# A change to a kernel

A Trainium2 kernel in raw Bass. Each change is traced through the code before it is run; then its result is given, and at the end why.

## The inputs

From the reference program:

~~~python
kernel_name = 'mk_conv_preact_d2_conv_nhwc64_85dc10'
_drawn_inputs = setup_inputs
def setup_inputs(seed: int = 0):
    np.random.seed(seed)
    _w = jnp.asarray
    def _rec_inputs():
        import jax
        import jax.numpy as jnp
        _gk = jax.random.key(seed)
        x = -0.000125 + 0.9999 * jax.random.normal(jax.random.fold_in(_gk, 1), (8, 256, 256, 64), jnp.float32)
        return x
    x = _rec_inputs()
    def _L0_conv_setup():
        import jax, jax.numpy as jnp
        import numpy as np
        MODES = 16
        DIMS = 2
        WIDTH = 64
        key = jax.random.key(seed)
        k1, k2, k3, k4 = jax.random.split(key, 4)
        scale = 1.0 / (np.sqrt(2.0) * WIDTH * WIDTH)
        bound = np.sqrt(1.0 / WIDTH)
        x = jax.random.normal(k1, (8, 256, 256, WIDTH), dtype=jnp.float32)
        conv = scale * jax.random.normal(k2, (2, MODES, MODES, WIDTH, WIDTH), dtype=jnp.float32)
        skip_kernel = jax.random.uniform(k3, (WIDTH, WIDTH), minval=-bound, maxval=bound, dtype=jnp.float32)
        skip_bias = jax.random.uniform(k4, (WIDTH,), minval=-bound, maxval=bound, dtype=jnp.float32)
        return {'x': x, 'conv': conv, 'skip_kernel': skip_kernel, 'skip_bias': skip_bias}
    _L0_conv_all = _L0_conv_setup()
    _L0_conv_in = {k: v for k, v in _L0_conv_all.items() if k in ('conv', 'skip_kernel', 'skip_bias', )}
    del _L0_conv_all
    def _L1_conv_setup():
        import jax, jax.numpy as jnp
        import numpy as np
        def _complex_matmul_2d(a, w):
            wr, wi = (w[..., 0], w[..., 1])
            ar, ai = (jnp.real(a), jnp.imag(a))
            out_r = jnp.einsum('bixy,ioxy->boxy', ar, wr) - jnp.einsum('bixy,ioxy->boxy', ai, wi)
            out_i = jnp.einsum('bixy,ioxy->boxy', ai, wr) + jnp.einsum('bixy,ioxy->boxy', ar, wi)
            return out_r + 1j * out_i
        key = jax.random.key(seed)
        ks = jax.random.split(key, 5)
        B, M, N, C, NM = (16, 256, 256, 64, 32)
        x = jax.random.normal(ks[0], (B, M, N, C), dtype=jnp.float32)
        fw_scale = 1.0 / (C * C) ** 0.5 * 0.5
        fw1 = jax.random.normal(ks[1], (C, C, NM, NM, 2), dtype=jnp.float32) * fw_scale
        fw2 = jax.random.normal(ks[2], (C, C, NM, NM, 2), dtype=jnp.float32) * fw_scale
        W = jax.random.normal(ks[3], (C, C), dtype=jnp.float32) * (1.0 / C ** 0.5)
        b = jnp.zeros((C,), dtype=jnp.float32)
        return {'x': x, 'fw1': fw1, 'fw2': fw2, 'W': W, 'b': b}
    _L1_conv_all = _L1_conv_setup()
    _L1_conv_in = {k: v for k, v in _L1_conv_all.items() if k in ('fw1', 'fw2', 'W', 'b', )}
    del _L1_conv_all
    return {
        "x": x,
        "L0_conv_conv": _L0_conv_in["conv"],
        "L0_conv_skip_kernel": _L0_conv_in["skip_kernel"],
        "L0_conv_skip_bias": _L0_conv_in["skip_bias"],
        "L1_conv_fw1": _L1_conv_in["fw1"],
        "L1_conv_fw2": _L1_conv_in["fw2"],
        "L1_conv_W": _L1_conv_in["W"],
        "L1_conv_b": _L1_conv_in["b"],
    }
def setup_inputs(seed=0):
    import zlib
    import numpy as np
    out = dict(_drawn_inputs(seed))
    spreads = {'L1_conv_b': (0.0, 0.1)}
    factors = {'L0_conv_conv': 200.0, 'L1_conv_fw1': 200.0, 'L1_conv_fw2': 200.0, 'L1_conv_W': 200.0}
    for name, (base, spread) in spreads.items():
        noise = np.random.default_rng([zlib.crc32(name.encode()), seed]).standard_normal(out[name].shape)
        drawn = base * np.exp(spread * noise) if base else spread * noise
        out[name] = jnp.asarray(drawn.astype(out[name].dtype))
    for name, factor in factors.items():
        out[name] = (out[name] * factor).astype(out[name].dtype)
    return out
~~~

## The kernel

This version passes the check below. Parts that the changes do not touch are left out, as marked.

~~~python
from contextlib import ExitStack
import numpy as np
import concourse.bass as bass
from concourse import mybir
F32 = mybir.dt.float32
F16 = mybir.dt.float16
ALU = mybir.AluOpType
ACT = mybir.ActivationFunctionType
AX = mybir.AxisListType
N = 256
C = 64
P = 128
HALVES = N // P
K0 = 16
K1 = 32
EPS = 1e-5
CW = 16
QUADS = 4
ROW_W = 8
TURN_C = 4
COLUMN_K = 8
KC = 4
OH = C // 2
class Memory:
    def __init__(self, nc):
        self.nc, self.stack = nc, ExitStack()
    def sb(self, name, shape, dt=F32):
        return self.stack.enter_context(self.nc.sbuf_tensor(name, shape, dt))
    def ps(self, name, shape, dt=F32):
        return self.stack.enter_context(self.nc.psum_tensor(name, shape, dt))
    def sem(self, name):
        return self.stack.enter_context(self.nc.semaphore(name))
# ... lines 33 to 36 left out
def load_constants(nc, pairs):
    with Memory(nc) as m:
        landed = m.sem("constants_landed")
        with nc.Block() as block:
            @block.sync
            def _(sp):
# ... lines 43 to 56 stand in the diff
        column_ps = [m.ps(f"column_ps{i}", [P, COLUMN_K, C]) for i in range(2)]
        landed = [[m.sem(f"stage_landed{s}_{i}") for i in range(QUADS)] for s in range(2)]
# ... lines 59 to 65 left out
        turn_taken = [m.sem("turn_taken_act"), m.sem("turn_taken_dve")]
        columns_ready = m.sem("columns_ready")
# ... lines 68 to 80 stand in the diff
                image(2 * n + 1, 1, True, False)
                image(2 * n + 2, 0, True, False)
            image(B - 1, 1, True, True)
        @block.sync
        def _(sp):
            with sp.Fori(0, B) as b:
                for t in range(STEPS):
                    for i in range(QUADS):
                        hh, blk = divmod(i, 2)
                        sp.wait_ge(low, (b * STEPS + t) * QUADS + i + 1)
# ... lines 91 to 97 left out
        def _(act):
# ... lines 99 to 103 left out
            def take_rows(b, parity, t, lag):
# ... lines 105 to 108 left out
                nc.scalar.activation(rows[parity][:, :, j:j + ROW_W], row_ps[0][:, :, :].rearrange("p w c -> p c w"),
                                     ACT.Copy).then_inc(rows_taken[0], 1)
            def take_turn(b, s):
# ... lines 112 to 115 left out
                nc.scalar.activation(turned[:, :, c:c + TURN_C], turn_ps[0][:, :, :].rearrange("p c n -> p n c"),
                                     ACT.Copy).then_inc(turn_taken[0], 1)
            def take_columns(b):
# ... lines 119 to 135 stand in the diff
                    nb, nt = next_step(b, t)
# ... lines 137 to 146 left out
                    if lag and 2 * t + 1 < TURN_STEPS:
                        take_turn(b - 1, 2 * t + 1)
# ... lines 149 to 167 stand in the diff
            dve.sem_inc(gram_taken, 1)
            dve.sem_inc(modes_taken, 2)
            for i in range(2):
                dve.sem_inc(rows_taken[i], 1)
                dve.sem_inc(turn_taken[i], 1)
            dve.sem_inc(parts_used, 2)
            dve.sem_inc(columns_ready, 1)
            for i in range(2):
                dve.sem_inc(columns_taken[i], 1)
# ... lines 177 to 188 left out
            def take_turn(b, s):
# ... lines 190 to 193 left out
                nc.vector.tensor_copy(turned[:, :, c:c + TURN_C],
                                      turn_ps[1][:, :, :].rearrange("p c n -> p n c")).then_inc(turn_taken[1], 1)
# ... lines 196 to 199 left out
            def take_columns(b):
# ... lines 201 to 210 stand in the diff
                    ahead = not (last and t + 1 == STEPS)
# ... lines 212 to 223 left out
                    if lag and 2 * t + 1 < TURN_STEPS:
                        take_turn(b - 1, 2 * t + 1)
# ... lines 226 to 232 stand in the diff
            take_gram(B - 1)
# ... lines 234 to 240 stand in the diff
                pe.wait_ge(rows_taken[half], b * STEPS + t + 1)
# ... lines 242 to 310 left out
            pe.sem_inc(turn_ready, 2 * TURN_STEPS)
# ... lines 312 to 319 left out
def fw_slot(weights, f):
# ... lines 321 to 333 stand in the diff
        means = m.sb("means", [P, 2, B])
# ... lines 335 to 359 stand in the diff
        sums_ready = m.sem("sums_ready")
        means_ready = m.sem("means_ready")
# ... lines 362 to 373 stand in the diff
        U_ready = m.sem("U_ready")
        U_taken = m.sem("U_taken")
# ... lines 376 to 379 left out
        plane_taken = m.sem("plane_taken")
# ... lines 381 to 404 stand in the diff
                for r in range(2):
                    sp.dma_start(
# ... lines 407 to 412 stand in the diff
            for g in range(2):
                for first, row, plane in ((0, 0, g), (1, K0, g + 1)):
                    sp.wait_ge(plane_split, 2 * (plane + 1))
                    for part in range(2):
                        sp.dma_start(planes_d[:, :, part, g, row:row + K0 - first, :].rearrange("b y k c -> b y (k c)"),
# ... lines 418 to 458 stand in the diff
                    act.wait_ge(plane_ready, t + 1)
# ... lines 460 to 466 stand in the diff
            def step(ins):
# ... lines 468 to 487 stand in the diff
            for b in range(B):
                ins = nc.vector.tensor_tensor(scratch[:, b, :], products[:, b, :], w["eye_twice"][:, :], ALU.mult)
# ... lines 490 to 510 stand in the diff
            for d in range(2):
                rows = slice(d * C, (d + 1) * C)
                ins = nc.vector.scalar_tensor_tensor(out=mixed_in[rows, 0, d, :], in0=shift[rows, :], scalar=float(N),
# ... lines 514 to 527 stand in the diff
            for t in range(BANKS):
                for n in pieces_of(t):
                    dve.wait_ge(xm_high, n + 1)
                    v = xm_parts[n % 2]
# ... lines 532 to 564 stand in the diff
            step(nc.vector.tensor_tensor(flat(S_real), flat(S_real), flat(S_weighted), ALU.mult))
# ... lines 566 to 590 stand in the diff
            nc.tensor.matmul(ps_small[0:C, 64:64 + B], w["skip"][0:C, :], shift[0:C, :],
                             start=True, stop=True).then_inc(const_ready, 1)
            pe.wait_ge(A_ready, 1)
            for b in range(B):
                last = nc.tensor.matmul(ps_products[0:C, b * C:(b + 1) * C], products[0:C, b, :], A[0:C, b, :],
# ... lines 596 to 610 stand in the diff
                k = t * MB // MC
                if t * MB % MC == 0:
                    pe.wait_ge(weights_landed[k % 2], 32 * (k // 2 + 1))
# ... lines 614 to 621 stand in the diff
                    if j == MB - 1:
# ... lines 623 to 628 left out
            for b in range(B):
                last = nc.tensor.matmul(ps_small[0:C, 128 + b:129 + b], scratch[0:C, b, :], w["ones"][0:C, 0:1],
                                        start=True, stop=True)
            last.then_inc(square_ready, 1)
            pe.wait_ge(S_ready, 1)
            for t in range(6):
# ... lines 635 to 648 stand in the diff
COS_0, SIN_0 = ROWS_1, ROWS_1 + K0
ROWS = ROWS_1 + 2 * K0 - 1
# ... lines 651 to 657 left out
PARTS_IN = 8
def relay_part(copy, D, by_channel, n):
    part = slice(n * C // PARTS_IN, (n + 1) * C // PARTS_IN)
    v = by_channel[:, part, :]
    for dst, src in ((v[:, :, S1], D[:, SIN_1:ROWS_1, part]), (v[:, :, C1_AGAIN], D[:, COS_1 + 1:SIN_1, part]),
                     (v[:, :, C0], D[:, COS_0:SIN_0, part]), (v[:, :, S0], D[:, SIN_0:ROWS, part])):
        copy(dst, src.rearrange("p k c -> p c k"))
    copy(v[:, :, C1_FIRST], D[:, COS_1, part])
# ... lines 666 to 672 stand in the diff
    PASSES = C // OH
# ... lines 674 to 677 left out
    BANKS = 4
# ... lines 679 to 703 left out
    def flush_at(step):
        done = [number[k] + 1 for k in project_at(step)]
        return [blk for blk in range(K1 // FLUSH + 1) if rows_done(blk) in done]
# ... lines 707 to 713 stand in the diff
        out = [m.sb(f"project_out{i}", [P, 2, 2, 2, 2, FLUSH, C], F16) for i in range(2)]
# ... lines 715 to 718 left out
        ps = [m.ps(f"mix_ps{i}", [P, MG, 2, OH]) for i in range(BANKS)]
        ps_turn = [m.ps(f"mix_turn_ps{i}", [P, MG // 2, P]) for i in range(2)]
        ps_out = [m.ps(f"project_ps{i}", [P, 2, 2, 2, C]) for i in range(2)]
        landed = [m.sem(f"fw_landed{i}") for i in range(SL)]
# ... lines 723 to 740 left out
        def load(eng, f, n):
            chunk, part = divmod(n, PASSES)
            if n >= SL:
                eng.wait_ge(ready, (n - SL + 1) * KC)
            eng.dma_start(fw_slot(weights[n % SL], f), fw_chunk(fw[f], x_of(f, chunk * KC) * 2 * K1, part)
                          ).then_inc(landed[n % SL], 16)
        def row_pieces(blk, h):
            first, end = rows_of(blk)[0], rows_of(blk)[-1] + 1
# ... lines 749 to 752 left out
        def store(eng, blk, h, signal):
            eng.wait_ge(out_high, rows_done(blk))
            eng.wait_ge(out_low, rows_done(blk))
            rows, places = row_pieces(blk, h)
# ... lines 757 to 761 left out
        def stores_of(i):
# ... lines 763 to 771 stand in the diff
                if step % KC == KC - 1 and step // KC + SL < LOADS:
                    load(sp, 0, step // KC + SL)
            for i in range(2):
                sp.wait_ge(stored[i], stores_of(i))
        @block.gpsimd
        def _(pool):
            def place(slot):
                f = slot % KC % 2
                half = slice(f * C, (f + 1) * C)
# ... lines 781 to 790 left out
        def _(act):
            def take_turn(slot):
                for i in range(2):
                    act.wait_ge(turn_ready, 2 * slot + i + 1)
                    if i == 0:
                        before = slot - KC if slot % KC else slot - 2 * KC
                        if before >= 0:
                            act.wait_ge(out_ready, max(number[k] for k in range(K1 + 1) for f in terms(k)
                                                       if slot_of(f, k) == before) + 1)
                    y0 = i * MG // 2
                    nc.scalar.activation(
                        turned(slot)[:, :, :, :, :].rearrange("p f r b (j g) -> p (f r b) j g", g=MG)[:, :, :, y0:y0 + MG // 2],
                        ps_turn[i][:, :, :].rearrange("p g (j n) -> p n j g", j=4), ACT.Copy).then_inc(turn_taken, 1)
            def take_high(k):
# ... lines 805 to 808 left out
                act.wait_ge(out_ready, number[k] + 1)
# ... lines 810 to 817 stand in the diff
                for blk in flush_at(step):
# ... lines 819 to 827 left out
        def _(dve):
            def place(slot):
                f = 1 - slot % KC % 2
                src = slice((1 - f) * C, (2 - f) * C)
# ... lines 832 to 997 left out
            def load(b, ch):
                wq, hh = chunk_at(ch)
                sp.wait_ge(turn_ready, (b * CHUNKS + ch + 1) * UNITS)
                sp.dma_start(x_in[ch % X_SLOTS][:, :, :],
                             x[bass.ds(b, 1), hh * P:(hh + 1) * P, wq * W2:(wq + 1) * W2, :]
                             .rearrange("o h w c -> h (o w) c")).then_inc(x_landed[ch % X_SLOTS], 16)
# ... lines 1004 to 1223 left out
def dft_constants():
# ... lines 1225 to 1243 left out
    rows = parts(np.concatenate([np.cos(a), -np.sin(a[1:])], 0))
# ... lines 1245 to 1255 left out
    e[spread(4, K0 - 1)], e[spread(5, K0 - 1)] = low[1:K0], low[K0:]
# ... lines 1257 to 1274 stand in the diff
        apply = m.sb("apply", [P, B, 2, C, 2], F16)
        w = {name: m.sb(f"c_{name}", list(tables[name].shape), tables[name].dtype) for name in LAST_TABLES}
        early = m.stack.enter_context(ExitStack())
        first = early.enter_context(Memory(nc))
# ... lines 1279 to 1282 left out
        for name, shape in (("skip", [P, C]), ("skip_bias", [C, 1]), ("W", [P, C]), ("bias", [1, C])):
# ... lines 1284 to 1288 left out
        loads.append((w["bias"][:, :], bias.unsqueeze(0)))
# ... lines 1290 to 1301 stand in the diff
    import concourse.bacc as bacc
# ... lines 1303 to 1310 left out
        return nc.dram_tensor(name, a.shape, mybir.dt.from_np(a.dtype), kind=kind).ap()
# ... lines 1312 to 1316 left out
~~~

## The check

Each version is built for the chip and then run in the instruction-level simulator with its race detector on. The run must end, and the outputs must be finite and agree with the reference within bounds. A version can fail by a data race, a semaphore race, a deadlock, NaN or inf, wrong values, a read of memory that it has not written, or a refusal by the build. The simulator fills memory that was never written with NaN and refuses most reads of bytes that still belong to an earlier tile.

## Change 1, to the kernel above

~~~diff
--- before.py
+++ after.py
@@ -43,14 +43,13 @@
                 for dst, src in pairs:
                     sp.dma_start(dst, src).then_inc(landed, 16)
                 sp.wait_ge(landed, 16 * len(pairs))
-def pass_1(nc, B, x, modes_x, gram, rows_dft, cols_dft, eye):
+def pass_1(nc, B, x, modes, lent, gram, rows_dft, cols_dft, eye):
     with Memory(nc) as m:
         stage = [[m.sb(f"stage{s}_{i}", [P, CW, C]) for i in range(QUADS)] for s in range(2)]
         parts = [m.sb(f"parts{s}", [P, QUADS, CW, 2 * C], F16) for s in range(2)]
         rows = [m.sb(f"rows{i}", [P, C, P]) for i in range(2)]
         turned = m.sb("rows_turned", [P, P, C])
-        columns_out = [m.sb(f"columns_out{i}", [P, COLUMN_K, C]) for i in range(2)]
-        modes = m.sb("modes", [P, K1 // 2, 2 * K1])
+        columns_out = [lent[:, i * COLUMN_K * C:(i + 1) * COLUMN_K * C].rearrange("p (k c) -> p k c", c=C) for i in range(2)]
         row_ps = [m.ps(f"row_ps{i}", [P, ROW_W, C]) for i in range(2)]
         gram_ps = m.ps("gram_ps", [P, 512])
         turn_ps = [m.ps(f"turn_ps{i}", [P, TURN_C, P]) for i in range(2)]
@@ -68,13 +67,13 @@
         columns_taken = [m.sem("columns_taken_act"), m.sem("columns_taken_dve")]
         modes_ready = m.sem("modes_ready")
         modes_taken = m.sem("modes_taken")
-        modes_stored = m.sem("modes_stored")
         block = m.stack.enter_context(nc.Block())
         STEPS = P // CW
         HALF_STEPS = 2 * STEPS
         TURN_STEPS = C // (2 * TURN_C)
-        def modes_of(i):
-            return modes[:, :, :].rearrange("p (j i a) y -> p i a j y", i=2, a=COLUMN_K // 2)[:, i]
+        def modes_of(b, i, last):
+            image = modes[:, b:b + 1] if last else modes[:, bass.ds(b, 1), :, :, :]
+            return image.rearrange("p o (j i a) r y -> p i a (o j) (r y)", i=2, a=COLUMN_K // 2)[:, i]
         def images(eng, image):
             image(0, 0, False, False)
             with eng.Fori(0, (B - 2) // 2) as n:
@@ -119,17 +118,10 @@
                 act.wait_ge(columns_ready, 2 * b + 2)
                 nc.scalar.activation(columns_out[0][:, :, :], column_ps[0][:, :, :], ACT.Copy,
                                      scale=1 / 256).then_inc(columns_taken[0], 1)
-            def take_modes(b):
+            def take_modes(b, last):
                 act.wait_ge(modes_ready, 2 * b + 1)
-                act.wait_ge(modes_stored, 32 * b + 1)
-                nc.scalar.activation(modes_of(0), turn_ps[0][:, :, :].rearrange("p a (j y) -> p a j y", j=2),
+                nc.scalar.activation(modes_of(b, 0, last), turn_ps[0][:, :, :].rearrange("p a (j y) -> p a j y", j=2),
                                      ACT.Copy).then_inc(modes_taken, 1)
-            def store_modes(b, last):
-                act.wait_ge(modes_taken, 2 * b + 4)
-                for q in range(2):
-                    dst = modes_x[b:b + 1] if last else modes_x[bass.ds(b, 1), :, :, :, :]
-                    act.dma_start(dst.rearrange("o c (k q) r y -> q c (o k) (r y)", q=2)[q],
-                                  modes[q * C:(q + 1) * C, :, :]).then_inc(modes_stored, 16)
             def image(b, parity, lag, last):
                 for t in range(STEPS):
                     ahead = not (last and t + 1 == STEPS)
@@ -149,19 +141,14 @@
                     if lag and t == 5:
                         take_columns(b - 1)
                     if lag and t == 7:
-                        take_modes(b - 1)
-                if lag:
-                    store_modes(b - 1, False)
-            act.sem_inc(modes_stored, 1)
+                        take_modes(b - 1, False)
             for i in range(QUADS):
                 split(0, 0, i)
             images(act, image)
             for s in range(TURN_STEPS):
                 take_turn(B - 1, s)
             take_columns(B - 1)
-            take_modes(B - 1)
-            store_modes(B - 1, True)
-            act.wait_ge(modes_stored, 32 * B + 1)
+            take_modes(B - 1, True)
         @block.vector
         def _(dve):
             dve.sem_inc(low, 2 * QUADS)
@@ -201,10 +188,9 @@
                 dve.wait_ge(columns_ready, 2 * b + 3)
                 nc.vector.tensor_scalar(columns_out[1][:, :, :], column_ps[1][:, :, :], 1 / 256, None,
                                         ALU.mult).then_inc(columns_taken[1], 1)
-            def take_modes(b):
+            def take_modes(b, last):
                 dve.wait_ge(modes_ready, 2 * b + 2)
-                dve.wait_ge(modes_stored, 32 * b + 1)
-                nc.vector.tensor_copy(modes_of(1), turn_ps[1][:, :, :].rearrange("p a (j y) -> p a j y", j=2)
+                nc.vector.tensor_copy(modes_of(b, 1, last), turn_ps[1][:, :, :].rearrange("p a (j y) -> p a j y", j=2)
                                       ).then_inc(modes_taken, 1)
             def image(b, parity, lag, last):
                 for t in range(STEPS):
@@ -226,7 +212,7 @@
                     if lag and t == 6:
                         take_columns(b - 1)
                 if lag:
-                    take_modes(b - 1)
+                    take_modes(b - 1, False)
             for i in range(QUADS):
                 split(0, 0, i)
             images(dve, image)
@@ -234,7 +220,7 @@
             for s in range(TURN_STEPS):
                 take_turn(B - 1, s)
             take_columns(B - 1)
-            take_modes(B - 1)
+            take_modes(B - 1, True)
         @block.tensor
         def _(pe):
             def row_products(b, t, half):
@@ -321,13 +307,13 @@
     return weights[f * C:(f + 1) * C, :, :, :].rearrange("i o x y -> i o (x y)")
 def fw_chunk(fw, at, part):
     return fw.rearrange("i o x y r -> i o (x y r)")[:, part * OH:(part + 1) * OH, at:at + KC * 2 * K1]
-def norm_0(nc, B, gram, apply, modes_x, planes_d, x1, fw, fw_first, w):
+def norm_0(nc, B, gram, apply, planes_d, x1, fw, fw_first, fw_second, w):
     MODES = K0 * K0
     MC = 64
     MB = 32
     XB = 8
+    KH = K0 // 2
     with Memory(nc) as m:
-        xm = m.sb("x_modes", [P, B, K1, 2, K1])
         products = m.sb("products", [P, B, C])
         scratch = m.sb("scratch", [P, B, C])
         sums = m.sb("sums", [P, 2, B])
@@ -335,25 +321,26 @@
         var = m.sb("var", [P, B])
         std = m.sb("std", [P, B])
         rstd = m.sb("rstd", [P, B])
+        minus_rstd = m.sb("minus_rstd", [P, B])
         shift = m.sb("shift", [P, B])
         A = m.sb("A", [P, B, C])
+        both = m.sb("apply_both", [P, 2, B, 2, C], F16)
         const = m.sb("const", [C, B])
         mixed_in = m.sb("mixed_in", [P, MODES, 2, B])
         weights = [fw_first[:, :, :, :].rearrange("p o x y -> p (o x y)")[:, i * MC * C:(i + 1) * MC * C]
                    .rearrange("p (m o) -> p m o", o=C) for i in range(2)]
-        S = m.sb("S", [C, 2, K0, B, K0])
-        S_weighted, S_real = (x1[0:C, i * B // 2:(i + 1) * B // 2, :, :, :].rearrange("p b x r y -> p (b x r y)")
-                              .rearrange("p (r x b y) -> p r x b y", r=2, x=K0, b=B) for i in range(2))
-        cross_sum = m.sb("cross_sum", [C, B])
+        S = m.sb("S", [P, 2, KH, B, K0])
+        S_weighted = m.sb("S_weighted", [P, 2, KH, B, K0])
+        S_real = m.sb("S_real", [P, 2, KH, B, K0])
+        cross_sum = m.sb("cross_sum", [P, B])
         planes = [m.sb(f"planes{i}", [B * K0, XB, C]) for i in range(2)]
-        xm_parts = [m.sb(f"xm_parts{i}", [C, 2, 512], F16) for i in range(2)]
+        xm_parts = [m.sb(f"xm_parts{i}", [P, 2, 512], F16) for i in range(2)]
         plane_parts = m.sb("plane_parts", [B * K0, 3, 2, K0, C], F16)
         ps_products = m.ps("ps_products", [P, 512])
         ps_small = m.ps("ps_small", [P, 512])
-        ps_mix = [m.ps(f"ps_mix{i}", [P, 512]) for i in range(2)]
+        ps_mix = [m.ps(f"ps_mix{i}", [P, K0, 2, B]) for i in range(2)]
         ps_apply = [m.ps(f"ps_apply{i}", [P, 512]) for i in range(2)]
         ps_plane = [m.ps(f"ps_plane{i}", [P, XB, C]) for i in range(2)]
-        modes_landed = m.sem("modes_landed")
         fw_landed = m.sem("fw_first_landed")
         weights_landed = [m.sem(f"weights_landed{i}") for i in range(2)]
         products_ready = m.sem("products_ready")
@@ -362,12 +349,15 @@
         var_ready = m.sem("var_ready")
         std_ready = m.sem("std_ready")
         shift_ready = m.sem("shift_ready")
+        rstd_ready = m.sem("rstd_ready")
         const_ready = m.sem("const_ready")
         A_ready = m.sem("A_ready")
+        input_pool = m.sem("input_ready_pool")
         input_ready = m.sem("input_ready")
         mix_ready = m.sem("mix_ready")
         mix_taken = m.sem("mix_taken")
         S_ready = m.sem("S_ready")
+        both_ready = m.sem("apply_both_ready")
         apply_ready = m.sem("apply_ready")
         xm_high = m.sem("xm_high")
         xm_split = m.sem("xm_split")
@@ -381,24 +371,28 @@
         plane_split = m.sem("norm_plane_split")
         planes_stored = m.sem("layer_0_planes_stored")
         zeroed = m.sem("apply_zeroed")
+        both_zeroed = m.sem("apply_both_zeroed")
         centered = m.sem("centered")
         x1_ready = [m.sem(f"x1_ready{i}") for i in range(2)]
         chain = m.sem("vector_chain")
         block = m.stack.enter_context(nc.Block())
         BANKS = MODES // MB
-        PIECES = 4 * B
+        PIECES = 2 * B
         def piece(t):
-            b, q = divmod(t, 4)
-            return xm[0:C, b, :, :, :].rearrange("c x r y -> c (x r y)")[:, q * 512:(q + 1) * 512]
+            b, q = divmod(t, 2)
+            return x1[:, b, :, :, :].rearrange("p x r y -> p (x r y)")[:, q * 512:(q + 1) * 512]
         def pieces_of(bank):
             return range(bank * PIECES // BANKS, (bank + 1) * PIECES // BANKS)
         def plane_slots(t):
             plane, q = divmod(t, K0 // XB)
             return [plane_parts[:, plane, part, q * XB:(q + 1) * XB, :] for part in range(2)]
+        def input_modes(d, r, q):
+            dst = mixed_in[d * C:(d + 1) * C, :, r, :].rearrange("p (k q y) b -> p q k y b", q=2, y=K0)[:, q]
+            src = x1[q * C:(q + 1) * C, :, 0:KH, r if d == 0 else 1 - r, 0:K0].rearrange("p b k y -> p k y b")
+            scale = (minus_rstd if (d, r) == (1, 0) else rstd)[q * C:(q + 1) * C, :]
+            return dst, src, scale
         @block.sync
         def _(sp):
-            for b in range(B):
-                sp.dma_start(xm[0:C, b, :, :, :], modes_x[b]).then_inc(modes_landed, 16)
             for k in range(MODES // MC):
                 if k >= 2:
                     sp.wait_ge(mix_ready, (k - 1) * MC // MB)
@@ -407,6 +401,8 @@
                         weights[k % 2][r * C:(r + 1) * C, :, :],
                         w["conv"][r].rearrange("x y i o -> i (x y) o")[:, k * MC:(k + 1) * MC, :],
                     ).then_inc(weights_landed[k % 2], 16)
+            for f in range(2):
+                sp.dma_start(fw_slot(fw_second, f), fw_chunk(fw[f], f * (K1 - KC) * 2 * K1, 1)).then_inc(fw_landed, 16)
             sp.wait_ge(mix_ready, BANKS)
             for f in range(2):
                 sp.dma_start(fw_slot(fw_first, f), fw_chunk(fw[f], f * (K1 - KC) * 2 * K1, 0)).then_inc(fw_landed, 16)
@@ -418,41 +414,52 @@
                                      plane_parts[:, plane, part, first:, :].rearrange("p k c -> p (k c)"),
                                      ).then_inc(planes_stored, 16)
             for i in range(2):
-                sp.wait_ge(x1_ready[i], B)
+                sp.wait_ge(x1_ready[i], B // 2)
             sp.wait_ge(planes_stored, 16 * 8)
-            sp.wait_ge(fw_landed, 32)
+            sp.wait_ge(fw_landed, 64)
         @block.gpsimd
         def _(pool):
+            for d, other in ((0, 1), (1, 0)):
+                nc.gpsimd.memset(both[d * C:(d + 1) * C, :, :, other, :], 0.0).then_inc(both_zeroed, 1)
             for d, other in ((slice(0, C), 1), (slice(C, P), 0)):
                 nc.gpsimd.memset(apply[d, :, :, :, other], 0.0).then_inc(zeroed, 1)
+            pool.wait_ge(rstd_ready, 1)
+            for q in range(2):
+                dst, src, scale = input_modes(1, 1, q)
+                for k in range(KH):
+                    nc.gpsimd.tensor_tensor(dst[:, k], src[:, k], scale.unsqueeze(1).to_broadcast([C, K0, B]),
+                                            ALU.mult).then_inc(input_pool, 1)
             pool.wait_ge(zeroed, 2)
+            pool.wait_ge(both_ready, 4)
+            for d in range(2):
+                half = slice(d * C, (d + 1) * C)
+                for part in range(2):
+                    nc.gpsimd.tensor_copy(apply[half, :, part, :, d], both[half, part, :, d, :]).then_inc(apply_ready, 1)
             for t in range(6):
                 pool.wait_ge(plane_taken, 2 * (t + 1))
                 high, low = plane_slots(t)
                 nc.gpsimd.tensor_tensor(low, planes[t % 2][:, :, :], high, ALU.subtract).then_inc(plane_split, 1)
+            pool.wait_ge(apply_ready, 4)
         @block.scalar
         def _(act):
-            for b in range(B):
-                act.dma_start(xm[C:, b, 0:K0, :, :], modes_x[b, :, 0:K0]).then_inc(modes_landed, 16)
             for n in range(2):
                 act.wait_ge(var_ready, n + 1)
-                nc.scalar.activation(std[0:P >> n, :], var[0:P >> n, :], ACT.Sqrt).then_inc(std_ready, 1)
+                nc.scalar.activation(std[:, :], var[:, :], ACT.Sqrt).then_inc(std_ready, 1)
                 if n == 1:
                     act.wait_ge(centered, 1)
                     for b in range(1, B, 2):
-                        for odd in range(2):
-                            nc.scalar.activation(x1[odd * C:(odd + 1) * C, b, :, :, :].rearrange("p x r y -> p x (r y)"),
-                                                 xm[0:C, b, odd::2, :, :].rearrange("p x r y -> p x (r y)"), ACT.Copy,
-                                                 scale=rstd[0:C, b:b + 1]).then_inc(x1_ready[1], 1)
+                        v = x1[:, b, :, :, :].rearrange("p x r y -> p (x r y)")
+                        nc.scalar.activation(v, v, ACT.Copy, scale=rstd[:, b:b + 1]).then_inc(x1_ready[1], 1)
                     break
                 def high(t):
                     nc.scalar.activation(xm_parts[t % 2][:, 0, :], piece(t), ACT.Copy, scale=1 / 16).then_inc(xm_high, 1)
                 high(0)
                 high(1)
                 act.wait_ge(input_ready, 1)
+                act.wait_ge(input_pool, K0)
                 for t in range(PIECES):
                     act.wait_ge(U_ready, t + 1)
-                    nc.scalar.activation(piece(t), ps_apply[t % 2][0:C, :], ACT.Copy).then_inc(U_taken, 1)
+                    nc.scalar.activation(piece(t), ps_apply[t % 2][:, :], ACT.Copy).then_inc(U_taken, 1)
                     if t + 2 < PIECES:
                         high(t + 2)
                 for t in range(6):
@@ -460,7 +467,8 @@
                     if t >= 2:
                         act.wait_ge(plane_split, t - 1)
                     for dst in (plane_slots(t)[0], planes[t % 2][:, :, :]):
-                        nc.scalar.activation(dst, ps_plane[t % 2][0:B * K0, :, :], ACT.Copy).then_inc(plane_taken, 1)
+                        nc.scalar.activation(dst, ps_plane[t % 2][0:B * K0, :, :], ACT.Copy,
+                                             scale=-1.0 if t >= 4 else 1.0).then_inc(plane_taken, 1)
         @block.vector
         def _(dve):
             count = [0]
@@ -468,20 +476,21 @@
                 count[0] += 1
                 ins.then_inc(chain, 1)
                 dve.wait_ge(chain, count[0])
-            def norm(n, rows):
+            def norm(n):
                 dve.wait_ge(means_ready, n + 1)
-                step(nc.vector.tensor_copy(means[0:rows, :, :].rearrange("p s b -> p (s b)"), ps_small[0:rows, 0:2 * B]))
-                step(nc.vector.tensor_tensor(var[0:rows, :], means[0:rows, 0, :], means[0:rows, 0, :], ALU.mult))
-                step(nc.vector.tensor_tensor(var[0:rows, :], means[0:rows, 1, :], var[0:rows, :], ALU.subtract))
-                nc.vector.tensor_scalar(var[0:rows, :], var[0:rows, :], 0.0, EPS, ALU.max, ALU.add).then_inc(var_ready, 1)
+                step(nc.vector.tensor_copy(means[:, :, :].rearrange("p s b -> p (s b)"), ps_small[:, 0:2 * B]))
+                step(nc.vector.tensor_tensor(var[:, :], means[:, 0, :], means[:, 0, :], ALU.mult))
+                step(nc.vector.tensor_tensor(var[:, :], means[:, 1, :], var[:, :], ALU.subtract))
+                nc.vector.tensor_scalar(var[:, :], var[:, :], 0.0, EPS, ALU.max, ALU.add).then_inc(var_ready, 1)
                 dve.wait_ge(std_ready, n + 1)
-                step(nc.vector.reciprocal(rstd[0:rows, :], std[0:rows, :]))
-                step(nc.vector.tensor_tensor(std[0:rows, :], rstd[0:rows, :], rstd[0:rows, :], ALU.mult))
-                step(nc.vector.tensor_tensor(std[0:rows, :], std[0:rows, :], var[0:rows, :], ALU.mult))
-                step(nc.vector.tensor_scalar(std[0:rows, :], std[0:rows, :], -0.5, 1.5, ALU.mult, ALU.add))
-                step(nc.vector.tensor_tensor(rstd[0:rows, :], rstd[0:rows, :], std[0:rows, :], ALU.mult))
-                nc.vector.scalar_tensor_tensor(out=shift[0:rows, :], in0=means[0:rows, 0, :], scalar=-1.0,
-                                               in1=rstd[0:rows, :], op0=ALU.mult, op1=ALU.mult).then_inc(shift_ready, 1)
+                step(nc.vector.reciprocal(rstd[:, :], std[:, :]))
+                step(nc.vector.tensor_tensor(std[:, :], rstd[:, :], rstd[:, :], ALU.mult))
+                step(nc.vector.tensor_tensor(std[:, :], std[:, :], var[:, :], ALU.mult))
+                step(nc.vector.tensor_scalar(std[:, :], std[:, :], -0.5, 1.5, ALU.mult, ALU.add))
+                step(nc.vector.tensor_tensor(rstd[:, :], rstd[:, :], std[:, :], ALU.mult))
+                dve.sem_inc(rstd_ready, 1)
+                nc.vector.scalar_tensor_tensor(out=shift[:, :], in0=means[:, 0, :], scalar=-1.0,
+                                               in1=rstd[:, :], op0=ALU.mult, op1=ALU.mult).then_inc(shift_ready, 1)
                 dve.wait_ge(shift_ready, n + 1)
             dve.wait_ge(products_ready, 1)
             step(nc.vector.tensor_copy(products[:, :, :].rearrange("p b c -> p (b c)"), ps_products[:, 0:B * C]))
@@ -490,21 +499,34 @@
             step(ins)
             step(nc.vector.tensor_reduce(sums[:, 1, :], scratch[:, :, :], AX.X, ALU.add))
             step(nc.vector.tensor_scalar(sums[:, 1, :], sums[:, 1, :], 1 / N / N, None, ALU.mult))
-            dve.wait_ge(modes_landed, 32 * B)
-            nc.vector.tensor_scalar(sums[:, 0, :], xm[:, :, 0, 0, 0], 1 / N, None, ALU.mult).then_inc(sums_ready, 1)
-            norm(0, P)
+            for d in range(2):
+                nc.vector.tensor_scalar(sums[d * C:(d + 1) * C, 0, :], x1[0:C, :, 0, 0, 0], 1 / N, None,
+                                        ALU.mult).then_inc(sums_ready, 1)
+            norm(0)
+            step(nc.vector.tensor_scalar(minus_rstd[:, :], rstd[:, :], -1.0, None, ALU.mult))
             for b in range(B):
                 ins = nc.vector.scalar_tensor_tensor(out=A[:, b, :], in0=w["skip"][:, :], scalar=rstd[:, b:b + 1],
                                                      in1=w["eye_twice"][:, :], op0=ALU.mult, op1=ALU.add)
             ins.then_inc(A_ready, 1)
-            for b in range(B):
-                for d in range(2):
-                    rows = slice(d * C, (d + 1) * C)
-                    for r in range(2):
-                        src = xm[rows, b, 0:K0, r if d == 0 else 1 - r, 0:K0]
-                        dst = mixed_in[rows, :, r, b].rearrange("p (x y) -> p x y", x=K0)
-                        nc.vector.tensor_scalar(dst, src, rstd[rows, b:b + 1], -1.0 if (d, r) == (1, 0) else 1.0,
-                                                ALU.mult, ALU.mult)
+            dve.wait_ge(A_ready, 1)
+            dve.wait_ge(both_zeroed, 2)
+            halves = [slice(0, C), slice(C, P)]
+            for d, half in enumerate(halves):
+                ins = nc.vector.tensor_scalar(both[half, 0, :, d, :], A[half, :, :], 16.0, None, ALU.mult)
+                ins.then_inc(both_ready, 1)
+            dve.wait_ge(both_ready, 2)
+            for d, half in enumerate(halves):
+                nc.vector.scalar_tensor_tensor(out=both[half, 1, :, d, :], in0=A[half, :, :], scalar=16.0,
+                                               in1=both[half, 0, :, d, :], op0=ALU.mult,
+                                               op1=ALU.subtract).then_inc(both_ready, 1)
+            for d, r in ((0, 0), (0, 1), (1, 0)):
+                for q in range(2):
+                    dst, src, scale = input_modes(d, r, q)
+                    for k in range(KH):
+                        ins = nc.vector.tensor_tensor(dst[:, k], src[:, k], scale.unsqueeze(1).to_broadcast([C, K0, B]),
+                                                      ALU.mult)
+            step(ins)
+            dve.wait_ge(input_pool, K0)
             dve.wait_ge(const_ready, 1)
             step(nc.vector.tensor_scalar(const[:, :], ps_small[0:C, 64:64 + B], w["skip_bias"][:, 0:1], float(N),
                                          ALU.add, ALU.mult))
@@ -514,14 +536,6 @@
                                                      in1=mixed_in[rows, 0, d, :], op0=ALU.mult, op1=ALU.add)
                 step(ins)
             dve.sem_inc(input_ready, 1)
-            halves = [slice(0, C), slice(C, P)]
-            for j, d in enumerate(halves):
-                ins = nc.vector.tensor_scalar(apply[d, :, 0, :, j], A[d, :, :], 16.0, None, ALU.mult)
-            step(ins)
-            for j, d in enumerate(halves):
-                nc.vector.scalar_tensor_tensor(out=apply[d, :, 1, :, j], in0=A[d, :, :], scalar=16.0,
-                                               in1=apply[d, :, 0, :, j], op0=ALU.mult,
-                                               op1=ALU.subtract).then_inc(apply_ready, 1)
             dve.wait_ge(GA_ready, 1)
             nc.vector.tensor_tensor(scratch[0:C, :, :].rearrange("p b c -> p (b c)"), ps_products[0:C, 0:B * C],
                                     A[0:C, :, :].rearrange("p b c -> p (b c)"), ALU.mult).then_inc(AGA_ready, 1)
@@ -532,33 +546,29 @@
                     nc.vector.scalar_tensor_tensor(out=v[:, 1, :], in0=piece(n), scalar=1 / 16, in1=v[:, 0, :],
                                                    op0=ALU.mult, op1=ALU.subtract).then_inc(xm_split, 1)
                 dve.wait_ge(mix_ready, t + 1)
-                for odd in range(2):
-                    v = ps_mix[t % 2][odd * C:(odd + 1) * C, 0:MB * B].rearrange("p (k r b) -> p k r b", r=2, b=B)
-                    for r in range(2):
-                        for x0 in range(MB // K0):
-                            modes = v[:, x0 * K0 // 2:(x0 + 1) * K0 // 2, r, :].rearrange("p k b -> p b k")
-                            nc.vector.tensor_copy(S[:, r, t * MB // K0 + x0, :, odd::2], modes)
-                            ins = nc.vector.tensor_scalar(S_weighted[:, r, t * MB // K0 + x0, :, odd::2], modes, 2.0, None,
-                                                          ALU.mult)
+                for r in range(2):
+                    modes = ps_mix[t % 2][:, :, r, :].rearrange("p y b -> p b y")
+                    nc.vector.tensor_copy(S[:, r, t, :, :], modes)
+                    ins = nc.vector.tensor_scalar(S_weighted[:, r, t, :, :], modes, 2.0, None, ALU.mult)
                 ins.then_inc(mix_taken, 1)
             dve.wait_ge(mix_taken, BANKS)
-            step(nc.vector.tensor_tensor(S[:, 0, 0, :, 0], S[:, 0, 0, :, 0], const[:, :], ALU.add))
+            step(nc.vector.tensor_tensor(S[0:C, 0, 0, :, 0], S[0:C, 0, 0, :, 0], const[:, :], ALU.add))
             dve.sem_inc(S_ready, 1)
             def flat(t):
                 return t[:, :, :, :, :].rearrange("p r x b y -> p (r x b y)")
             step(nc.vector.tensor_copy(S_weighted[:, :, :, :, 0], S[:, :, :, :, 0]))
             step(nc.vector.tensor_scalar(flat(S_real), flat(S_weighted), 0.5, None, ALU.mult))
-            nc.vector.tensor_copy(S_real[:, 0, 0, :, 0], S[:, 0, 0, :, 0])
-            step(nc.vector.memset(S_real[:, 1, 0, :, 0], 0.0))
-            dve.wait_ge(U_taken, 4 * B)
+            nc.vector.tensor_copy(S_real[0:C, 0, 0, :, 0], S[0:C, 0, 0, :, 0])
+            step(nc.vector.memset(S_real[0:C, 1, 0, :, 0], 0.0))
+            dve.wait_ge(U_taken, PIECES)
             for b in range(B):
                 for r in range(2):
-                    ins = nc.vector.tensor_tensor(xm[0:C, b, 0:K0, r, 0:K0], xm[0:C, b, 0:K0, r, 0:K0],
+                    ins = nc.vector.tensor_tensor(x1[:, b, 0:KH, r, 0:K0], x1[:, b, 0:KH, r, 0:K0],
                                                   S_real[:, r, :, b, :], ALU.add)
             step(ins)
             for b in range(B):
                 for r in range(2):
-                    ins = nc.vector.scalar_tensor_tensor(out=S_real[:, r, :, b, :], in0=xm[0:C, b, 0:K0, r, 0:K0],
+                    ins = nc.vector.scalar_tensor_tensor(out=S_real[:, r, :, b, :], in0=x1[:, b, 0:KH, r, 0:K0],
                                                          scalar=2.0, in1=S_real[:, r, :, b, :], op0=ALU.mult,
                                                          op1=ALU.subtract)
             step(ins)
@@ -566,25 +576,25 @@
             step(nc.vector.tensor_reduce(cross_sum[:, :], S_real[:, :, :, :, :].rearrange("p r x b y -> p b (r x) y"),
                                          AX.XY, ALU.add))
             dve.wait_ge(square_ready, 1)
-            step(nc.vector.tensor_tensor(cross_sum[:, :], cross_sum[:, :], ps_small[0:C, 128:128 + B], ALU.add))
-            nc.vector.tensor_scalar(sums[0:C, 0, :], xm[0:C, :, 0, 0, 0], 1 / N, None, ALU.mult).then_inc(sums_ready, 1)
-            nc.vector.tensor_scalar(sums[0:C, 1, :], cross_sum[:, :], 1 / N / N, None, ALU.mult).then_inc(sums_ready, 1)
-            norm(1, C)
-            nc.vector.scalar_tensor_tensor(out=xm[0:C, :, 0, 0, 0], in0=means[0:C, 0, :], scalar=float(-N),
-                                           in1=xm[0:C, :, 0, 0, 0], op0=ALU.mult, op1=ALU.add).then_inc(centered, 1)
+            step(nc.vector.tensor_tensor(cross_sum[0:C, :], cross_sum[0:C, :], ps_small[0:C, 128:128 + B], ALU.add))
+            for d in range(2):
+                nc.vector.tensor_scalar(sums[d * C:(d + 1) * C, 0, :], x1[0:C, :, 0, 0, 0], 1 / N, None,
+                                        ALU.mult).then_inc(sums_ready, 1)
+            nc.vector.tensor_scalar(sums[:, 1, :], cross_sum[:, :], 2 / N / N, None, ALU.mult).then_inc(sums_ready, 1)
+            norm(1)
+            nc.vector.scalar_tensor_tensor(out=x1[0:C, :, 0, 0, 0], in0=means[0:C, 0, :], scalar=float(-N),
+                                           in1=x1[0:C, :, 0, 0, 0], op0=ALU.mult, op1=ALU.add).then_inc(centered, 1)
             dve.wait_ge(centered, 1)
             for b in range(0, B, 2):
-                for odd in range(2):
-                    nc.vector.tensor_scalar(x1[odd * C:(odd + 1) * C, b, :, :, :].rearrange("p x r y -> p x (r y)"),
-                                            xm[0:C, b, odd::2, :, :].rearrange("p x r y -> p x (r y)"), rstd[0:C, b:b + 1],
-                                            None, ALU.mult).then_inc(x1_ready[0], 1)
+                v = x1[:, b, :, :, :].rearrange("p x r y -> p (x r y)")
+                nc.vector.tensor_scalar(v, v, rstd[:, b:b + 1], None, ALU.mult).then_inc(x1_ready[0], 1)
         @block.tensor
         def _(pe):
             for p in range(2):
                 last = nc.tensor.matmul(ps_products[:, 0:B * C].rearrange("p (b c) -> p b c", c=C), w["sum_parts"][:, p, :],
                                         gram[:, :, p * C:(p + 1) * C], start=(p == 0), stop=(p == 1))
             last.then_inc(products_ready, 1)
-            pe.wait_ge(sums_ready, 1)
+            pe.wait_ge(sums_ready, 2)
             nc.tensor.matmul(ps_small[:, 0:2 * B], w["pair_mean"][:, :], sums[:, :, :].rearrange("p s b -> p (s b)"),
                              start=True, stop=True).then_inc(means_ready, 1)
             pe.wait_ge(shift_ready, 1)
@@ -596,15 +606,15 @@
                                         start=True, stop=True)
             last.then_inc(GA_ready, 1)
             def apply_to_modes(t):
-                b = t // 4
+                b = t // 2
                 if t == 0:
-                    pe.wait_ge(apply_ready, 2)
+                    pe.wait_ge(both_ready, 4)
                 if t >= 2:
                     pe.wait_ge(U_taken, t - 1)
                 pe.wait_ge(xm_split, t + 1)
                 for n, (p, q) in enumerate(((0, 0), (0, 1), (1, 0))):
-                    last = nc.tensor.matmul(ps_apply[t % 2][0:C, :], apply[0:C, b, q, :, 0], xm_parts[t % 2][:, p, :],
-                                            start=(n == 0), stop=(n == 2))
+                    last = nc.tensor.matmul(ps_apply[t % 2][:, :], both[:, q, b, :, :].rearrange("p j o -> p (j o)"),
+                                            xm_parts[t % 2][:, p, :], start=(n == 0), stop=(n == 2))
                 last.then_inc(U_ready, 1)
             pe.wait_ge(input_ready, 1)
             for t in range(BANKS):
@@ -614,8 +624,9 @@
                 if t >= 2:
                     pe.wait_ge(mix_taken, t - 1)
                 for j in range(MB):
-                    mode = t * MB + j
-                    last = nc.tensor.matmul(ps_mix[t % 2][j % 2 * C:(j % 2 + 1) * C, j // 2 * 2 * B:(j // 2 + 1) * 2 * B],
+                    y, odd = divmod(j, 2)
+                    mode = t * MB + odd * K0 + y
+                    last = nc.tensor.matmul(ps_mix[t % 2][odd * C:(odd + 1) * C, y, :, :],
                                             weights[k % 2][:, mode % MC, :],
                                             mixed_in[:, mode, :, :].rearrange("p r b -> p (r b)"),
                                             start=True, stop=True)
@@ -635,14 +646,16 @@
                 plane, q = divmod(t, K0 // XB)
                 if t >= 2:
                     pe.wait_ge(plane_taken, 2 * (t - 1))
-                r, eye = ((0, "eye"), (1, "eye"), (0, "minus_eye"))[plane]
+                r = (0, 1, 0)[plane]
                 for x in range(XB):
+                    k, odd = divmod(q * XB + x, 2)
+                    half = slice(odd * C, (odd + 1) * C)
                     last = nc.tensor.matmul(ps_plane[t % 2][0:B * K0, x, :],
-                                            S[:, r, q * XB + x, :, :].rearrange("c b y -> c (b y)"), w[eye][0:C, 0:C],
+                                            S[half, r, k, :, :].rearrange("c b y -> c (b y)"), w["eye"][half, half],
                                             start=True, stop=True)
                 last.then_inc(plane_ready, 1)
-            pe.wait_ge(sums_ready, 3)
-            nc.tensor.matmul(ps_small[0:C, 0:2 * B], w["pair_mean"][0:C, 0:C], sums[0:C, :, :].rearrange("p s b -> p (s b)"),
+            pe.wait_ge(sums_ready, 5)
+            nc.tensor.matmul(ps_small[:, 0:2 * B], w["pair_mean"][:, :], sums[:, :, :].rearrange("p s b -> p (s b)"),
                              start=True, stop=True).then_inc(means_ready, 1)
 COS_1, SIN_1 = 0, K1 + 1
 ROWS_1 = 2 * K1 + 1
@@ -666,7 +679,7 @@
     return copy(v.rearrange("p c (a e) -> p c a e", e=8)[:, :, :, 4:6],
                 D[:, COS_1 + 1:SIN_1, part].rearrange("p (a e) c -> p c a e", e=2))
 PROJECT_SCALE = 1.0 / (N * float(np.sqrt(np.float32(N * (N // 2 + 1)))))
-def mix_project(nc, B, x1, fw, fw_first, planes_1, w):
+def mix_project(nc, B, x1, fw, weights, planes_1, w):
     SL = 2
     MG = K1 // 4
     R = 2 * 2 * B
@@ -707,7 +720,6 @@
     def rows_done(blk):
         return max(number[k] for k in rows_of(blk)) + 1
     with Memory(nc) as m:
-        weights = [fw_first] + [m.sb(f"fw{i}", [P, OH, KC, 2 * K1]) for i in range(1, SL)]
         blocks = [m.sb(f"blocks{i}", [P, 2, 2, B, K1]) for i in range(KC)]
         mixed = [m.sb(f"mixed{i}", [P, MG, 2, C]) for i in range(KC)]
         T = [m.sb(f"mix_turned{i}", [P, 2, 2, B, K1]) for i in range(KC + 1)]
@@ -763,9 +775,8 @@
             return 64 * len([blk for blk in range(K1 // FLUSH + 1) if blk % 2 == i])
         @block.sync
         def _(sp):
-            sp.sem_inc(landed[0], 32)
-            for n in range(1, SL):
-                load(sp, 0, n)
+            for n in range(SL):
+                sp.sem_inc(landed[n], 32)
             for step in range(STEPS + 8):
                 for blk in flush_at(step):
                     store(sp, blk, 0, stored)
@@ -810,8 +821,6 @@
                 nc.scalar.activation(out[blk % 2][:, 0, :, :, :, at, :].rearrange("p n g h c -> p (n g h) c"),
                                      ps_out[number[k] % 2][:, :, :, :, :].rearrange("p n g h c -> p (n g h) c"), ACT.Copy,
                                      scale=PROJECT_SCALE).then_inc(out_high, 1)
-            for n in range(1, SL):
-                load(act, 1, n)
             for step in range(STEPS + 8):
                 for k in project_at(step):
                     take_high(k)
@@ -1257,18 +1266,17 @@
     t["waves_h0"] = e
     eye = np.eye(P, dtype=np.float32)
     t["eye"] = eye
-    t["minus_eye"] = -eye[:C, :C]
     t["eye_twice"] = np.concatenate([eye[:C, :C]] * 2, 0)
     t["ones"] = np.ones((P, 1), np.float32)
     c = np.arange(P)
     same = (c[:, None] % C == c[None, :] % C)
     t["sum_parts"] = np.stack([same, 2 * same], 1).astype(np.float32)
-    t["pair_mean"] = (((c[:, None] // 2) == (c[None, :] % C) // 2) * 0.5).astype(np.float32)
+    t["pair_mean"] = (((c[:, None] % C // 2) == (c[None, :] % C) // 2) * 0.25).astype(np.float32)
     return t
 def two_fourier_layers(nc, x, conv, skip_kernel, skip_bias, fw1, fw2, W, bias, y, tables):
     B = x.shape[0]
     scratch = {}
-    for name, shape, dt in (("modes_x", (B, C, K1, 2, K1), F32), ("planes_0", (B, K0, 2, 2, ROWS - ROWS_1, C), F16),
+    for name, shape, dt in (("planes_0", (B, K0, 2, 2, ROWS - ROWS_1, C), F16),
                             ("planes_1", (2, P, 2, 2, ROWS_1, C), F16)):
         scratch[name] = nc.dram_tensor(name, shape, dt, kind="Internal").ap()
     with Memory(nc) as m:
@@ -1290,12 +1298,13 @@
         w["conv"] = conv
         load_constants(nc, loads)
         gram = first.sb("gram", [P, B, 2 * C])
-        pass_1(nc, B, x, scratch["modes_x"], gram, w["rows_dft"], w["cols_dft"], w["eye"])
+        x1 = first.sb("x1", [P, B, K1 // 2, 2, K1])
+        lent = apply[:, :, :, :, :].rearrange("p b q c w -> p (b q c w)").bitcast(F32)
+        pass_1(nc, B, x, x1, lent, gram, w["rows_dft"], w["cols_dft"], w["eye"])
         with Memory(nc) as mm:
-            x1 = mm.sb("x1", [P, B, K1 // 2, 2, K1])
-            fw_first = mm.sb("fw_first", [P, OH, KC, 2 * K1])
-            norm_0(nc, B, gram, apply, scratch["modes_x"], scratch["planes_0"], x1, (fw1, fw2), fw_first, w)
-            mix_project(nc, B, x1, (fw1, fw2), fw_first, scratch["planes_1"], w)
+            weights = [mm.sb(f"fw{i}", [P, OH, KC, 2 * K1]) for i in range(2)]
+            norm_0(nc, B, gram, apply, scratch["planes_0"], x1, (fw1, fw2), *weights, w)
+            mix_project(nc, B, x1, (fw1, fw2), weights, scratch["planes_1"], w)
         early.close()
         pass_2(nc, B, x, y, apply, scratch["planes_0"], scratch["planes_1"], w)
 def kernel(x, L0_conv_conv, L0_conv_skip_kernel, L0_conv_skip_bias, L1_conv_fw1, L1_conv_fw2, L1_conv_W, L1_conv_b):
~~~

### Trace

1. Hunks in order.
- `pass_1`: `modes` becomes the caller's `x1`; `columns_out` lives in `lent`; `modes_stored` and `store_modes` go; `modes_of(b, i, last)` indexes by image.
- `norm_0` memory: `xm` goes; `minus_rstd`, `both` (fp16) are new; `S`, `S_weighted`, `S_real` become [P, 2, 8, B, 16]; `ps_mix` is [P, 16, 2, B]; new semaphores `rstd_ready`, `input_pool`, `both_ready`, `both_zeroed`; `PIECES` = 16.
- SP: loads `fw_second`; waits `x1_ready` >= 4, `fw_landed` >= 64.
- Pool: zeroes `both`, scales part of `mixed_in`, copies `both` into `apply`.
- ACT: in-place work on `x1`; plane sign by `scale`.
- DVE: `norm` on 128 partitions, `minus_rstd`, `both`, `mixed_in`, statistics.
- PE: `sums_ready` 2 and 5, `both` as stationary, new mode order, `w["eye"][half, half]`.
- `mix_project`: both slots preloaded. Tables: `pair_mean`. Caller: `x1` in `first`, `lent` from `apply`.

2. `lent`: `apply` holds 8·2·64·2·2 = 4096 B = 1024 fp32; two `columns_out` of 512 fill it exactly. Pool's memset of `apply` sits in the next block, as the reuse of pass_1's freed memory already requires.

3. SBUF in `pass_1`: stage 32768, parts 32768, rows 65536, turned 32768 = 163840. Before: plus `columns_out` 4096 and `modes` 4096. After: plus `x1` 8·16·2·32·4 = 32768. Growth 24576 B. With `apply` and `gram`: 204800 plus tables, against about 212992. The table shapes are left out, so the total cannot be formed; the margin is about 8 KiB. In `norm_0`, `xm` (65536) goes and `fw1` (32768), two S tensors (16384), `both` (8·2·2·64·2 = 4096) come: smaller.

4. `modes_of`: k = (j i a) = 2·2·4 = 16, result p, a, j, (r y) = [128, 4, 2, 64], matching `turn_ps` "p a (j y)". The old store mapped partition half q and row k to x = 2k+q, so `x1` has that layout, the one the old code wrote with `odd::2`. Each image has its own slice, so the removed `modes_stored` waits guarded nothing that remains; `modes_taken` still counts 2 per image.

5. Statistics. Old table: rows 0..63 weighted 0.5. New: both halves, 0.25, four terms; `sums[:, 0]` is written on both halves from `x1[0:C, :, 0, 0, 0]`, `sums[:, 1]` is equal on both halves through `sum_parts`. Mean of a channel pair results. Second round: `cross_sum` halves hold even-x and odd-x partial sums; 0.25·2 = 0.5 on each, square term on the lower half only: same as before. `sums_ready`: 2, then 2+2+1 = 5; PE waits 2 and 5. Counts agree.

6. `x1` in place. `mixed_in` reads raw modes: DVE before `input_ready`, Pool counted by `input_pool` = 2·8 = 16 = K0. ACT waits on both before overwriting `piece(0)`. The first `sums` read precedes through `means_ready`. Piece t: `high(t)`, DVE low (`xm_split`), PE, `U_ready` >= t+1, then ACT's write. For t=2, `high(2)` rewrites `xm_parts[0]` after `U_ready` 1. Last: `U_taken` 16, which DVE awaits before the add. Closed.

7. Mode order. `mixed_in` mode = (k q y) = x·16+y; weights "(x y)". Bank t: mode = 32t+16·odd+y, so x = 2t+odd; t=7 gives modes 224..255; `mode % 64` stays in chunk t//2. `S[:, r, t]` has partition half odd, k = t, aligned with `x1[:, b, 0:KH]`. `ps_mix` is 256 fp32 = 1 KiB. Each matmul has start=True and nothing accumulates.

8. Weight slots. `fw_second` gets part 1 at chunk 0: `load(n=1)` gives chunk 0, part 1. `fw_landed` 4·16 = 64. `landed[1]` is preset to 32, the sum of the two removed loads. `weights[1]` has no earlier user in `norm_0`.

9. `both`. Pool's memsets give `both_zeroed` 2; DVE waits `A_ready`, `both_zeroed`, writes highs (`both_ready` 2), waits, lows (4); PE and Pool wait 4. The stationary is [128, 128] fp16, block diagonal. Pool's copies into `apply` follow `pool.wait_ge(zeroed, 2)`.

10. Operands in `input_modes`. `src` and `scale` both start at q·64; the output starts at d·64. Both inputs share a quadrant, so the hang and refusal in the Trainium skill, "VectorE: DVE Perf Modes", do not apply. On Pool with q=0, input is on partitions 0..63 and output on 64..127; the Trainium skill does not say whether such a shift is accepted. A refusal stays possible.

11. `rstd_ready`. The increment follows `step(...)` on the last `rstd` write, so Pool reads final values; the second `norm` rewrites `rstd` long after DVE's `input_pool` wait. The second increment (to 2) comes after that too. `minus_rstd` reads `rstd` after a step, and is itself stepped.

12. `mixed_in` writes on DVE: only the last carries `step(ins)`; earlier ones are covered in queue order, and the later read-modify of mode 0 on (1,1) follows `input_pool` >= 16.

13. Plane matmuls, the new partition use. For t=0: x=0 uses `S[0:64]`, `eye[0:64, 0:64]`; x=1 uses `S[64:128]`, `eye[64:128, 64:128]`; alternately through x=7. The operands' start partition sets the row tile, so consecutive matmuls come from row tiles 0 and 64. All write `ps_plane[t % 2][0:128, x, :]`; the tensor is 8·64·4 = 2048 B, one bank, all four quadrants. Before, every one started at partition 0. Does any wait separate x=0 from x=1? The loop has none; only `last.then_inc(plane_ready, 1)` follows. The Trainium skill, "PSUM — Partial Sum Buffer", states that different row tiles may not access one bank at once, that software must synchronise them, and that measured collisions raise error 1004 at four or more columns; these write 64. "TensorE: Matmul & The Clock Gate" states that matmuls of different row groups run concurrently, so program order of completion does not keep them apart. This is an unordered bank conflict, on every trip t = 0..5.

14. Other matmuls: `ps_mix` alternates column tiles with K=128, which is allowed; `ps_apply` and `pair_mean` use all 128 rows. The plane sign: t = 4, 5 are plane 2, scale −1 replaces `minus_eye`.

15. Tail: `centered` on the lower half is x=0; scaling uses 128-partition `rstd`; `x1_ready` 4 each for even and odd b. Pool's final `apply_ready` 4 matches four copies.

16. Weighing. Counts, layouts and values agree throughout. Two build refusals stay possible (steps 3, 10) but are not shown by printed lines. The conflict of step 13 is in the instruction stream on every schedule and is met at the first plane, x=1. The forecast is a data race by PSUM bank conflict; a pass remains if the detector treats TensorE queue order as sufficient there.

Verdict before the run: it fails with a data race (chance of passing: 36 in 100).

### Result

The version failed with a data race.

~~~text
PsumBankConflict: PSUM bank conflict (core 0): PE WRITE(ps_plane0) and the earlier PE WRITE(ps_plane0) both use PSUM bank 6, partitions 0-31, and nothing orders them: the earlier instruction is PE instruction #6661 and engine PE is only synchronized with PE instructions through #6649. PSUM collision: two Tensor Engine matmuls from different row tiles (stationary operands at SBUF partitions 0 and 64, tiling mode 64x128) write the same PSUM bank quadrant (partitions 0-127 and 0-127) without ordering. The PE array runs different row tiles of one tiling mode concurrently; on trn2 this is NRT error 1004 (PSUM_COLLISION) at 4 or more fp32 columns per matmul and silently wrong sums at 1-2 columns.
Prior Instruction I-6160 :  PE Matmult wait:S[S_ready]>=1 out=[dt.float32@ps_plane0_set:[[512, 128], [1, 64]]] in=[dt.float32@c_eye_set:[[128, 64], [1, 64]], dt.float32@S_set:[[2048, 64], [1, 128]]] start_tensor_calc=True stop_tensor_calc=True tile_size=(64, 128) tile_position=(0, 0) 
Current Instruction I-6161 :  PE Matmult out=[dt.float32@ps_plane0_set+64:[[512, 128], [1, 64]]] in=[dt.float32@c_eye_set+8256:[[128, 64], [1, 64]], dt.float32@S_set+131072:[[2048, 64], [1, 128]]] start_tensor_calc=True stop_tensor_calc=True tile_size=(64, 128) tile_position=(64, 0) 
~~~

## Trying a fix

Step 13 found it: I-6160 and I-6161 are x=0 and x=1 of the first plane, reading S from partitions 0 and 64 into ps_plane0, bank 6. Contracting all 128 partitions against 128 rows of eye leaves one row tile and selects the same half by column.

~~~diff
--- before.py
+++ after.py
@@ -652,5 +652,5 @@
                     half = slice(odd * C, (odd + 1) * C)
                     last = nc.tensor.matmul(ps_plane[t % 2][0:B * K0, x, :],
-                                            S[half, r, k, :, :].rearrange("c b y -> c (b y)"), w["eye"][half, half],
+                                            S[:, r, k, :, :].rearrange("c b y -> c (b y)"), w["eye"][:, half],
                                             start=True, stop=True)
                 last.then_inc(plane_ready, 1)
~~~

Every plane matmul now spans all 128 rows, so no two row tiles share a bank, on any trip. The columns of eye in half keep one x and multiply the other by zero; both halves of S are written before S_ready. No count or space changes. The remaining risk is a later fault in the statistics, the in-place scaling of x1 or the preloaded slots, which the stopped run had not reached; the counts printed there agree, so a pass is likely. Chance of passing: 85 in 100.

The patched version failed with a data race.

~~~text
RaceCondition: Serialization hazard (Pool instruction with Q7 core 0 reading SBUF partitions 64-79 then Pool instruction with Q7 core 4 reading SBUF partitions 64-79): the earlier instruction is Pool instruction #29 and engine Pool is only synchronized with Pool instructions through #25 when the current instruction issues; two Q7 cores both reading, or both writing, the same 16 SBUF partitions at the same time can corrupt data and hang the Pool engine (seen on trn2 hardware). Make the Pool engine wait for the earlier instruction's completion before it issues the current one.
Earlier instruction:
I-5415 :  PL TensorCopy out=[dt.float16@apply_set+131201:[[2048, 64], [256, 8], [2, 64]]] in=[dt.float16@apply_both_set+132160:[[2048, 64], [128, 8], [1, 64]]]  update:S[apply_ready]++1
Current instruction:
[cut]
~~~

### A second try, on top of the first

The first fault is gone, and a Pool hazard that it hid now shows. I-5415, Pool #29, is the last tensor_copy into apply (d=1, part=1). It starts at partition 64, so core 0 reads 64-79. The current instruction is cut. It is likely the first plane subtraction, whose operands start at partition 0, so core 4 reads 64-79. The change put the copies ahead of that loop, but its only wait there, plane_taken, says nothing of them; pool.wait_ge(apply_ready, 4) stands after the loop. The wait has to precede the loop. The memsets, the input_modes products and the copies all cover 64 partitions from 0 or 64, so cores 0 to 3 keep their own partitions; plane_taken already covers the products, since ACT awaits input_pool first.

~~~diff
--- before.py
+++ after.py
@@ -436,4 +436,5 @@
                 for part in range(2):
                     nc.gpsimd.tensor_copy(apply[half, :, part, :, d], both[half, part, :, d, :]).then_inc(apply_ready, 1)
+            pool.wait_ge(apply_ready, 4)
             for t in range(6):
                 pool.wait_ge(plane_taken, 2 * (t + 1))
~~~

Four copies give apply_ready exactly 4, and they wait on nothing that comes from the plane loop, so the added wait cannot deadlock. Once it passes, all 64-partition Pool work before the subtractions is complete, reads and writes alike. No space or count changes. What remains is the part that this run did not reach: the second statistics, the in-place scaling and the preloaded weight slots, whose printed counts agree. Chance of passing: 84 in 100.

The patched version passed the check.

The run confirms that the two edits together satisfy the check and that the statistics, scaling and slots behind them pass; it was not run on a chip. The patch cures both faults. The later `pool.wait_ge(apply_ready, 4)` is now redundant. The printed lines show no other place to mend.

## Why change 1 failed

First fault: different row tiles of one tiling mode run concurrently and may not write one PSUM bank × quadrant unsynchronised, as the PSUM page cited in step 13 states. Before the change every plane matmul read `w[eye][0:C, 0:C]`, one row tile, so queue order sufficed. A chip would be harmed: at 64 columns both sources give error 1004 (not run on a chip).

Second fault: a Pool compute instruction counts its Q7 cores from the start partition of its operand, 16 partitions to a core. Two instructions that start at different partitions can therefore put two cores on the same 16, and program order on Pool does not keep those apart. If both read, or both write, those 16, the later one needs a wait that covers the earlier one's completion, or an explicit drain between the two. Before the change DVE wrote `apply`, and Pool's memsets of it were awaited by `pool.wait_ge(zeroed, 2)` ahead of the plane loop. The new copies had no such wait there. The message's current instruction is cut, so that it is the first plane subtraction is inferred from the code; the pass with the wait just ahead of that loop supports it. The message reports this hazard as seen on trn2 hardware.

The trace in hindsight. Step 13 decided the first failure: it named the pair x=0 and x=1, row tiles 0 and 64, one bank, 64 columns. The second fault escaped the trace. Step 9 checked what Pool's copies wait for, and step 15 checked that `apply_ready` reaches 4, but neither asked whether that wait comes before the plane subtractions.

The failing version reached the simulator, so both refusal doubts are settled for this check: SBUF space in step 3, where the table shapes were left out, and Pool's shift from partitions 0..63 to 64..127 in step 10. The doubt of step 16 is settled too: the detector does not accept TensorE queue order across row tiles of one tiling mode that write one bank × quadrant. Step 2 rested on ordering between blocks that no printed line shows; the patched version keeps `lent` and passes, which settles nothing about the chip.

To carry over. When a change moves matmul operands to a different start partition, list the row tile of each matmul that writes one PSUM tensor. Two row tiles of one tiling mode writing one bank × quadrant need a wait or an explicit drain between them, or separate banks; contracting over all 128 partitions removes the second row tile. When a change adds Pool instructions, list their start partitions too, and, where nothing orders them already, put a completion wait wherever two different Q7 cores would both read, or both write, the same 16 partitions, or one would read what the other wrote.
